# A change to a kernel

A Trainium2 kernel in raw Bass. Each change is traced through the code before it is run; then its result is given, and at the end why.

## The inputs

The reference program's inputs, by name, type and shape:

~~~text
L0_attn_hidden_states: float32 [1, 1024, 512]
L0_attn_Wq_a: float32 [512, 192]
L0_attn_q_a_ln_w: float32 [192]
L0_attn_Wq_b: float32 [192, 6144]
L0_attn_Wkv_a: float32 [512, 128]
L0_attn_kv_a_ln_w: float32 [64]
L0_attn_Wkv_b: float32 [64, 8192]
L0_attn_Wo: float32 [4096, 512]
L0_ffn_weight: float32 [512, 512]
L0_ffn_bias: float32 [512]
L0_ffn_lora_A: float32 [3, 16, 512]
L0_ffn_lora_B: float32 [3, 512, 16]
L0_ffn_lora_start_indices: int32 [4]
L1_attn_wq: float32 [512, 512]
L1_attn_bq: float32 [512]
L1_attn_wk: float32 [512, 128]
L1_attn_bk: float32 [128]
L1_attn_wv: float32 [512, 128]
L1_attn_bv: float32 [128]
L1_ffn_weight: float32 [512, 512]
L2_attn_w_q: float32 [512, 512]
L2_attn_w_k: float32 [512, 512]
L2_attn_w_v: float32 [512, 512]
L2_attn_w_o: float32 [512, 512]
L2_ffn_gate_w: float32 [1376, 512]
L2_ffn_up_w: float32 [1376, 512]
L2_ffn_down_w: float32 [512, 1376]
L2_ffn_gate_scale: float32 []
L2_ffn_up_scale: float32 []
L2_ffn_down_scale: float32 []
L3_attn_w_down: float32 [128, 512]
L3_attn_b_down: float32 [128]
L3_attn_w_up: float32 [512, 128]
L3_attn_b_up: float32 [512]
L3_attn_gate1: float32 []
L3_attn_hy_in_w: float32 [552, 128]
L3_attn_hy_conv_w: float32 [288, 1, 7]
L3_attn_hy_conv_b: float32 [288]
L3_attn_hy_dt_bias: float32 [4]
L3_attn_hy_A_log: float32 [4]
L3_attn_hy_D: float32 [4]
L3_attn_hy_fcD_w: float32 [4, 256]
L3_attn_hy_norm_w: float32 [256]
L3_attn_hy_out_w: float32 [128, 256]
L3_ffn_gate_w: float32 [8, 512]
L3_ffn_base_w: float32 [512, 512]
L3_ffn_base_b: float32 [512]
L3_ffn_lora_A: float32 [8, 16, 512]
L3_ffn_lora_B: float32 [8, 512, 16]
~~~

## The kernel

This version passes the check below. Parts that the changes do not touch are left out, as marked.

~~~python
from contextlib import ExitStack
import numpy as np
import concourse.bass as bass
from concourse import mybir
P = 128
T = 1024
NT = T // P
D = 512
KC = D // P
LN_EPS = 1e-5
ALU = mybir.AluOpType
ACT = mybir.ActivationFunctionType
# ... lines 13 to 19 left out
class Chip:
    def __init__(self, nc, ctx, consts):
# ... lines 22 to 26 left out
        self.ident = self.sb("ident", [P, P])
# ... lines 28 to 37 left out
        self.ps = ctx.enter_context(nc.psum_tensor("ps", [P, 8, 512], F32))
# ... lines 39 to 66 left out
def start(chip, x_dram):
# ... lines 68 to 70 left out
    with nc.Block() as block:
        @block.sync
        def _(sp):
# ... lines 74 to 76 left out
            sp.dma_start(chip.ident[:], chip.consts["ident"]).then_inc(s_load, 16)
# ... lines 78 to 82 left out
class Norms:
    def __init__(self, chip, residual, last, rows=None, src=None, turn_bank=None):
        self.chip, self.residual, self.last = chip, residual, last
# ... lines 86 to 90 left out
        self.order = [at for step in self.steps for at in step]
# ... lines 92 to 94 left out
        chip.spent(ln_stats=4 * N, ln_prepared=2 * N, ln_pow=N, ln_ready=N,
                   ln_moved=NT // 2 if residual else 0, ln_summed=NT if residual else 0, ln_scaled=NT,
                   ln_turned=0 if last else NT, ln_copied=0 if last else NT)
    def count(self, kind, at, each):
        return self.base[kind] + each * (self.order.index(at) + 1)
    def wait_tile(self, engine, kind, t):
        engine.wait_ge(self.chip.sem("ln_" + kind), self.base[kind] + t + 1)
    def statistics(self, dve, n, p):
        chip, nc = self.chip, self.chip.nc
# ... lines 104 to 115 left out
        pair = slice(2 * p, 2 * p + 2)
        nc.vector.tensor_scalar(chip.prepared[:, n, 1, pair], chip.moments[:, n, pair, 1], LN_EPS, None,
                                ALU.add).then_inc(s_prepared, 1)
        nc.vector.tensor_scalar(chip.prepared[:, n, 0, pair], chip.moments[:, n, pair, 0], -1.0, None,
                                ALU.mult).then_inc(s_prepared, 1)
    def add_scaled(self, dve, p):
        chip, nc = self.chip, self.chip.nc
# ... lines 123 to 133 left out
        chip, nc = self.chip, self.chip.nc
# ... lines 135 to 141 left out
    def gpsimd(self, pool):
        chip, nc = self.chip, self.chip.nc
        s_prepared, s_pow, s_ready, s_moved = (chip.sem("ln_" + n) for n in ("prepared", "pow", "ready", "moved"))
        moved = self.base["moved"]
        for n, p in self.order:
            pair = slice(2 * p, 2 * p + 2)
            pool.wait_ge(s_prepared, self.count("prepared", (n, p), 2) - 1)
            nc.gpsimd.tensor_tensor(chip.applied[:, n, 0, pair], chip.prepared[:, n, 1, pair],
# ... lines 150 to 152 left out
            if n:
                nc.gpsimd.tensor_tensor(chip.applied[:, n, 1, pair], chip.prepared[:, n, 0, pair],
                                        chip.applied[:, n, 0, pair], ALU.mult).then_inc(s_ready, 1)
                continue
            if self.last:
                nc.gpsimd.tensor_tensor(chip.spare[:], chip.prepared[:, n, 0, pair], chip.applied[:, n, 0, pair],
                                        ALU.mult).then_inc(s_moved, 1)
                pool.wait_ge(s_moved, moved + 1)
                nc.gpsimd.tensor_tensor(chip.applied[:, n, 1, pair], chip.spare[:], chip.offsets[:, pair],
                                        ALU.add).then_inc(s_ready, 1)
                pool.wait_ge(s_ready, self.count("ready", (n, p), 1))
            else:
                nc.gpsimd.tensor_tensor(chip.spare[:], chip.prepared[:, n, 0, pair], chip.applied[:, n, 0, pair],
                                        ALU.mult).then_inc(s_ready, 1)
                pool.wait_ge(s_ready, self.count("ready", (n, p), 1))
                nc.gpsimd.tensor_tensor(chip.offsets[:, pair], chip.offsets[:, pair], chip.spare[:],
# ... lines 169 to 172 left out
        chip, nc = self.chip, self.chip.nc
# ... lines 174 to 186 left out
        chip = self.chip
# ... lines 188 to 190 left out
    def tensor(self, pe):
        if self.last:
            return
        chip, nc = self.chip, self.chip.nc
        for t in range(NT):
            self.wait_tile(pe, "scaled", t)
            for c in range(KC):
                mm = nc.tensor.transpose(chip.ps[:, self.turn_bank(t), c * P:(c + 1) * P],
                                         chip.f[:, t, c * P:(c + 1) * P], chip.ident[:])
# ... lines 200 to 203 left out
        chip = self.chip
# ... lines 205 to 211 left out
    chip.normed = True
    return Norms(chip, True, chip.last, rows, src, turn_bank)
def renorm(chip, add_f, loads=None):
    if chip.normed:
        chip.normed = False
# ... lines 217 to 239 left out
        self.chip, self.name, self.mem = chip, name, ExitStack()
        self.side = chip.side
        chip.side = "right" if chip.side == "left" else "left"
# ... lines 243 to 247 left out
    def load(self, sp, dst, src):
        sp.dma_start(dst, src).then_inc(self.sem, 16)
# ... lines 250 to 270 left out
    nc, ps, yT = chip.nc, chip.ps, chip.yT
# ... lines 272 to 341 left out
def l1_ffn(chip, add_f):
    nc, ps, yT = chip.nc, chip.ps, chip.yT
# ... lines 344 to 348 left out
    with ExitStack() as mem:
# ... lines 350 to 357 left out
        with nc.Block() as block:
# ... lines 359 to 398 left out
            def _(pe):
                for o in range(KC):
                    pe.wait_ge(s_b, 2 + 6 * (o + 1))
                    for c in range(KC):
                        mm = nc.tensor.transpose(ps[:, o, c * P:(c + 1) * P], pos[:, o, c * P:(c + 1) * P],
                                                 chip.ident[:])
# ... lines 405 to 414 left out
def l2_ffn_weights(chip, a):
# ... lines 416 to 423 left out
    def loads(sp):
        for i, name in enumerate(("gs", "us", "ds")):
            sp.dma_start(w.sc[:, i:i + 1], a["l2f_" + name].partition_broadcast(P)).then_inc(w.s_s, 16)
        for i in range(3):
            cols = slice(w.cuts[i], w.cuts[i + 1])
            sp.dma_start(w.g[:, :, cols], weights_view(a["l2f_g"])[:, :, cols]).then_inc(w.s_w[i], 16)
            sp.dma_start(w.u[:, :, cols], weights_view(a["l2f_u"])[:, :, cols]).then_inc(w.s_w[i], 16)
# ... lines 431 to 434 left out
def l2_ffn(chip, add_f):
    nc, ps, yT = chip.nc, chip.ps, chip.yT
# ... lines 437 to 445 left out
    with ExitStack() as mem:
# ... lines 447 to 452 left out
        with nc.Block() as block:
            @block.tensor
            def _(pe):
                for n, (m, h) in enumerate(jobs):
                    M = P if m < FULL else REST
# ... lines 458 to 469 left out
                for t in range(NT):
                    if t >= 2:
                        pe.wait_ge(s_f, b_f + t - 1)
                    for m in range(NM):
                        M = P if m < FULL else REST
# ... lines 475 to 479 left out
            def _(act):
                act.wait_ge(s_s, 48)
                for n, (m, h) in enumerate(jobs):
                    M = P if m < FULL else REST
# ... lines 484 to 490 left out
            def _(dve):
                dve.wait_ge(s_s, 48)
                for n, (m, h) in enumerate(jobs):
                    M = P if m < FULL else REST
# ... lines 495 to 542 left out
def l3_attn(chip, add_f):
    nc, ps, yT = chip.nc, chip.ps, chip.yT
# ... lines 545 to 551 left out
    with ExitStack() as mem:
# ... lines 553 to 607 left out
        chip.spent(l3a_pe_done=2, l3a_pool_done=NT)
        for r in range(2):
            src = mid if r == 0 else u
            bp, ba, bv, bo = (chip.base("l3a_" + n) for n in ("pe_done", "act_done", "dve_done", "pool_done"))
            with nc.Block() as block:
                @block.tensor
                def _(pe):
# ... lines 615 to 638 left out
                    for t in range(NT):
                        pe.wait_ge(s_act, ba + 13 + t)
                        mm = nc.tensor.transpose(ps[:, t // 4, (t % 4) * P:(t % 4 + 1) * P], urow[:, t, :],
                                                 chip.ident[:])
# ... lines 643 to 744 left out
def l3_ffn(chip, add_f):
    nc, ps, yT = chip.nc, chip.ps, chip.yT
# ... lines 747 to 752 left out
    with ExitStack() as mem:
# ... lines 754 to 767 left out
        with nc.Block() as block:
            @block.tensor
            def _(pe):
# ... lines 771 to 776 left out
                for t in range(NT):
                    pe.wait_ge(s_lw, t + 1)
                    mm = nc.tensor.transpose(ps[:, 4 + t // 4, (t % 4) * P:(t % 4 + 1) * P], low[:, t, :],
                                             chip.ident[:])
# ... lines 781 to 849 left out
GROUPS = HEADS // GROUP
HALVES = 2
SPAN = T // HALVES
UNITS = GROUPS * HALVES
QT = NT // HALVES
STEPS = NT * 2
# ... lines 856 to 858 left out
ST_BANKS = 3
# ... lines 860 to 862 left out
TURN_STEP = STEPS - AHEAD + 2
PV_STEP = [(2 * j + 4, 2 * j + 5) for j in range(6)] + [(16, 17), (17, 18)]
OUT_STEP, TURN_OUT_STEP = 19, 21
def rows_out(chip, name, w):
    nc, ps, f, yT = chip.nc, chip.ps, chip.f, chip.yT
    s_row, b_row = chip.shared("rows", NT)
    s_t, s_c = (chip.sem(name + n) for n in ("_out_turned", "_out_copied"))
    with ExitStack() as mem:
        following = chip.next_weights()
        norms = stage_norms(chip, (s_row, b_row), lambda t: ps[:, t, :], lambda t: t)
        with nc.Block() as block:
# ... lines 874 to 879 left out
            def _(pe):
                for t in range(NT):
                    for c in range(KC):
                        mm = nc.tensor.transpose(ps[:, t, c * P:(c + 1) * P], f[:, t, c * P:(c + 1) * P], chip.ident[:])
# ... lines 884 to 895 left out
                    nc.scalar.copy(yT[:, :, t * P:(t + 1) * P],
                                   ps[:, t, :].rearrange("p (c q) -> p c q", c=KC)).then_inc(s_c, 1)
                norms.scalar(act)
            @block.gpsimd
            def _(pool):
                norms.gpsimd(pool)
            @block.vector
            def _(dve):
                for k in range(len(norms.steps)):
                    norms.vector(dve, k)
                norms.vector_end(dve)
def small_attn_weights(chip, a, name, kv_heads, rope):
    NV = kv_heads * HD
    w = Weights(chip, name)
    w.wq, w.wk, w.wv = w.sb("wq", [P, KC, D]), w.sb("wk", [P, KC, NV]), w.sb("wv", [P, KC, NV])
    if rope:
        w.bv = w.sb("bv", [P, NV])
        w.cos, w.sin = w.sb("cos", [P, T]), w.sb("sin", [P, T])
        w.bq, w.bk = w.sb("bq", [P, 4]), w.sb("bk", [P, 2])
    else:
        w.wo = w.sb("wo", [P, KC, D])
    w.transfers(8 if rope else 4)
    def loads(sp):
        w.load(sp, w.wq[:], weights_view(a[name + "_wq"]))
        w.load(sp, w.wk[:], weights_view(a[name + "_wk"]))
        w.load(sp, w.wv[:], weights_view(a[name + "_wv"]))
        if rope:
            w.load(sp, w.cos[:], a[name + "_cos"])
            w.load(sp, w.sin[:], a[name + "_sin"])
            w.load(sp, w.bq[:], a[name + "_bq"])
            w.load(sp, w.bk[0:64, :], a[name + "_bk"])
            w.load(sp, w.bv[:], a[name + "_bv"].partition_broadcast(P))
        else:
            w.load(sp, w.wo[:], weights_view(a[name + "_wo"]))
    w.loads = loads
    return w
def small_attn(chip, add_f, name, kv_heads, rope):
    nc, ps, f, yT = chip.nc, chip.ps, chip.f, chip.yT
    SCALE = float(HD) ** -0.5
    OWN_KEYS = kv_heads == HEADS
    KP = 2 if OWN_KEYS else 1
    NV = kv_heads * HD
    NP = 2 if rope else 1
    w = chip.take_ahead()
    renorm(chip, add_f)
    q_dram = nc.dram_tensor(f"{name}_q_parts", (2 * HD, HEADS, T), F32).ap()
    k_dram = nc.dram_tensor(f"{name}_k_parts", (2 * HD, kv_heads, T), F32).ap()
    with ExitStack() as mem:
        def sb(n, shape, dt=F32):
            return mem.enter_context(nc.sbuf_tensor(f"{name}_{n}", shape, dt, side=w.side))
        vext = sb("vext", [P, NT, kv_heads, 2 * HD])
        high, low = sb("high", [P, 2, NP, SPAN], F32R), sb("low", [P, 2, NP, SPAN], F32R)
        q = sb("q", [P, SLOTS, 2, T], F32R)
        k = sb("k", [P, SLOTS, KP, T], F32R)
        q_bits, k_bits = q[:].bitcast(F32), k[:].bitcast(F32)
        prob = sb("prob", [P, 4, GROUP, SPAN])
        osb = sb("osb", [P, SPAN])
        mx = sb("mx", [P, 2, 2, 2, QT, 2])
        mcol = sb("mcol", [P, 4 * QT])
        mrow = sb("mrow", [4 * QT, P], F32R)
        rden = sb("rden", [P, 2, QT, GROUP])
        if rope:
            tmp, res, ab = sb("tmp", [P, 4, SPAN]), sb("res", [P, 2, 2, SPAN]), sb("ab", [P, 2, 2, SPAN])
            s_bias, s_rot, s_pt, s_vb = (chip.sem(f"{name}_{n}") for n in ("biased", "rotated", "pool_rotated", "v_biased"))
        def by_heads(rows):
            return rows.rearrange("e h t -> h e t")
        units = []
        if rope:
            units.append((w.wk, w.bk, [0, 64], [0, 1], 64, k_dram[:, :, :]))
            for g in range(2):
                units.append((w.wq, w.bq, [(2 * i + g) * P for i in range(2)], [2 * i + g for i in range(2)], P,
                              q_dram[:, 16 * g:16 * g + 16, :]))
        else:
            for m in range(4):
                units.append((w.wk, None, [m * P], [0], P, k_dram[:, 8 * m:8 * m + 8, :]))
                units.append((w.wq, None, [m * P], [0], P, q_dram[:, 8 * m:8 * m + 8, :]))
        NU = len(units)
        NJ = 2 * NU
        JOB_PIECES = KC * NP
        UNIT_PIECES = 2 * JOB_PIECES
# ... lines 976 to 985 stand in the diff
        s_low, b_low = chip.shared("sa_qk_low", NP * NJ)
        stores = [chip.shared(f"sa_qk_stored{i}", 32 * NP * (NJ // 2)) for i in range(2)]
        s_first, b_first = chip.shared("sa_first_loaded", 16 * 8)
        LOADS = 16 * 8
        loaded = [chip.shared(f"sa_heads_loaded{i}", LOADS * len(range(i, GROUPS, SLOTS)) - (LOADS // 2 if i == 0 else 0))
                  for i in range(SLOTS)]
        placed = [chip.shared(f"sa_max_placed{i}", 64 * (UNITS // 2)) for i in range(2)]
        s_v, b_v = chip.shared("sa_v", NT)
        s_vout, b_vout = chip.shared("sa_v_out", NT)
        s_one, b_one = chip.shared("sa_ones", 2)
        s_vone, b_vone = chip.shared("sa_v_ones", 1)
        s_mm, b_mm = chip.shared("sa_max_scores", UNITS * PAIRS_OF_MAX)
        s_red, b_red = chip.shared("sa_reduced", UNITS * PAIRS_OF_MAX)
        s_neg, b_neg = chip.shared("sa_negated", UNITS)
        s_mt, b_mt = chip.shared("sa_max_turned", UNITS)
        s_mrow, b_mrow = chip.shared("sa_max_rows", UNITS)
        s_st, b_st = chip.shared("sa_scores", UNITS * STEPS)
        s_exp, b_exp = chip.shared("sa_exps", 2 * UNITS * STEPS)
        s_pv, b_pv = chip.shared("sa_pv", UNITS * NT)
        s_oev, b_oev = chip.shared("sa_o_out", UNITS)
        s_ot, b_ot = chip.shared("sa_o_turned", UNITS)
        s_rd, b_rd = chip.shared("sa_recip", UNITS)
        s_out, b_out = chip.shared("sa_o_done", UNITS)
        O = ps[:, ST_BANKS, :]
        V_BANKS = (0, 1, 2, 3) if rope else (2, 3, 0, 1)
        following = chip.next_weights() if rope else None
        def proj_bank(u, i, h):
            if rope:
                return 4 * (u % 2) + 2 * i + h
            return 2 * (u if u < 3 else (u - 3) % 2) + h
        def proj(J, i):
            u, h = divmod(J, 2)
            return ps[0:units[u][4], proj_bank(u, i, h), :]
        def wait_stored(engine, J):
            if J >= 2:
                s, b = stores[J % 2]
                engine.wait_ge(s, b + 32 * NP * (J // 2))
        max_at, turn_at = {}, {}
        ring = []
        for at in range(-1, TOTAL):
            for m in range(BEFORE) if at < 0 else [at + BEFORE]:
                if m < UNITS * PAIRS_OF_MAX:
                    max_at.setdefault(at, []).append(m)
                    ring.append(("pair", m))
                if at == -1 and m == FIRST_TURN:
                    ring.append(("turn", 0))
            if at >= 0 and at % STEPS == TURN_STEP and at // STEPS + 1 < UNITS:
                turn_at[at // STEPS + 1] = at
                ring.append(("turn", at // STEPS + 1))
            if at >= TURN_OUT_STEP and (at - TURN_OUT_STEP) % STEPS == 0:
                ring.append(("out", (at - TURN_OUT_STEP) // STEPS))
        ring.append(("out", UNITS - 1))
        ring_of = {job: r for r, job in enumerate(ring)}
        def banks(job):
            first = ST_BANKS + 1 + 2 * (ring_of[job] % RING)
            return ps[:, first:first + 2, :]
        def st(at, hf):
            return ps[:, (2 * at + hf) % ST_BANKS, :]
        def wait_bank(engine, job):
            r = ring_of[job] - RING
            if r < 0:
                if rope:
                    engine.wait_ge(s_rot, 6 * 4)
                else:
                    engine.wait_ge(s_low, b_low + 6)
                return
            kind, n = ring[r]
            if kind == "pair":
                engine.wait_ge(s_red, b_red + n + 1)
            elif kind == "out":
                engine.wait_ge(s_out, b_out + n + 1)
            else:
                engine.wait_ge(s_mrow, b_mrow + n + 1)
        def place(m):
            u, i = divmod(m, PAIRS_OF_MAX)
            p, rest = divmod(i, QT * 2)
            return u, p, rest // 2, rest % 2
        def v_rows(t):
            return ps[:, V_BANKS[t % 4], 0:NV].rearrange("p (h e) -> p h e", e=HD)
        def step_of(at):
            u, s = divmod(at, STEPS)
            return u, s // 2, s % 2
        pv_at = {}
        for u in range(UNITS):
            for j in range(NT):
                for c in range(2):
                    pv_at.setdefault(min(u * STEPS + PV_STEP[j][c], TOTAL - 1), []).append((u, j, c))
        def unit_ended(at, lag):
# ... lines 1074 to 1080 stand in the diff
                def store(J):
                    u, h = divmod(J, 2)
                    M, rows = units[u][4], units[u][5]
                    E = HD // NP
                    for i in range(NP):
                        sp.wait_ge(s_high, b_high + NP * J + i + 1)
                        sp.dma_start(by_heads(rows[E * i:E * i + E, :, SPAN * h:SPAN * h + SPAN]),
                                     high[0:M, J % 2, i, :].bitcast(F32)).then_inc(stores[J % 2][0], 16)
                        sp.wait_ge(s_low, b_low + NP * J + i + 1)
                        sp.dma_start(by_heads(rows[HD + E * i:HD + E * i + E, :, SPAN * h:SPAN * h + SPAN]),
                                     low[0:M, J % 2, i, :].bitcast(F32)).then_inc(stores[J % 2][0], 16)
                def stored(J):
                    for i in range(2):
                        s, b = stores[i]
                        sp.wait_ge(s, b + 32 * NP * ((J + 2 - i) // 2))
                def load_q(g, s, cols):
                    slot = g % SLOTS
                    for hf in range(2):
                        heads = slice(g * GROUP + hf, (g + 1) * GROUP, 2)
                        sp.dma_start(q_bits[64 * hf:64 * hf + 2 * HD, slot, :, cols], q_dram[:, heads, cols]).then_inc(s, 16)
                        sp.dma_start(q_bits[64 * hf + 2 * HD:64 * hf + 3 * HD, slot, :, cols],
                                     q_dram[0:HD, heads, cols]).then_inc(s, 16)
                def load_k(g, s):
                    slot = g % SLOTS
                    for hf in range(2):
                        heads = slice(g * GROUP + hf, (g + 1) * GROUP, 2) if OWN_KEYS else slice(g, g + 1)
                        sp.dma_start(k_bits[64 * hf:64 * hf + HD, slot, :, :], k_dram[0:HD, heads, :]).then_inc(s, 16)
                        sp.dma_start(k_bits[64 * hf + HD:64 * hf + 3 * HD, slot, :, :], k_dram[:, heads, :]).then_inc(s, 16)
                def load(g):
                    load_k(g, loaded[g % SLOTS][0])
                    load_q(g, loaded[g % SLOTS][0], slice(0, T))
                def place_max(u):
                    sp.wait_ge(s_mrow, b_mrow + u + 1)
                    g, half = divmod(u, HALVES)
                    for hf in range(2):
                        row = 64 * hf + MAX_ROW
                        for p in range(2):
                            rows = slice(QT * (2 * hf + p), QT * (2 * hf + p) + QT)
                            sp.dma_start(q_bits[row:row + 1, g % SLOTS, p, SPAN * half:SPAN * half + SPAN],
                                         mrow[rows, :].bitcast(F32)).then_inc(placed[u % 2][0], 16)
                store(0)
                store(1)
                stored(1)
                sp.wait_ge(s_one, b_one + 2)
                load_k(0, s_first)
                store(2)
                stored(2)
                load_q(0, s_first, slice(0, SPAN))
                store(3)
                stored(3)
                load_q(0, loaded[0][0], slice(SPAN, T))
                load(1)
                if rope:
                    load(2)
                    store(4)
                    place_max(0)
                    store(5)
# ... lines 1138 to 1147 stand in the diff
                    if u == 1 and following:
                        following.loads(sp)
                    place_max(u)
                    g, half = divmod(u, HALVES)
                    if half == 1 and SLOTS <= g + SLOTS - 1 < GROUPS:
                        sp.wait_ge(s_st, b_st + g * HALVES * STEPS)
                        load(g + SLOTS - 1)
            @block.gpsimd
            def _(pool):
                for hf in range(2):
                    nc.gpsimd.memset(k_bits[64 * hf + 32:64 * hf + 64, :, :, :], 1.0).then_inc(s_one, 1)
                pool.wait_ge(s_one, b_one + 2)
                nc.gpsimd.memset(vext[:, :, :, HD:2 * HD], 1.0).then_inc(s_vone, 1)
                if not rope:
                    return
                w.wait(pool)
                pool.wait_ge(s_rot, 6 * DIRECT)
                for J in range(DIRECT, NJ):
                    h, par, r = J % 2, J % 2, 6 * (J - DIRECT)
                    cols = slice(SPAN * h, SPAN * h + SPAN)
                    pool.wait_ge(s_bias, 2 * (J - DIRECT) + 2)
                    nc.gpsimd.tensor_tensor(tmp[:, 0, :], ab[:, par, 0, :], w.cos[:, cols], ALU.mult).then_inc(s_pt, 1)
                    nc.gpsimd.tensor_tensor(tmp[:, 1, :], ab[:, par, 1, :], w.sin[:, cols], ALU.mult).then_inc(s_pt, 1)
                    nc.gpsimd.tensor_tensor(tmp[:, 2, :], ab[:, par, 0, :], w.sin[:, cols], ALU.mult).then_inc(s_pt, 1)
                    nc.gpsimd.tensor_tensor(tmp[:, 3, :], ab[:, par, 1, :], w.cos[:, cols], ALU.mult).then_inc(s_pt, 1)
                    pool.wait_ge(s_high, b_high + NP * (J - 1))
                    pool.wait_ge(s_low, b_low + NP * J)
                    pool.wait_ge(s_pt, r + 4)
                    nc.gpsimd.tensor_tensor(res[:, par, 0, :], tmp[:, 0, :], tmp[:, 1, :], ALU.subtract).then_inc(s_pt, 1)
                    nc.gpsimd.tensor_tensor(res[:, par, 1, :], tmp[:, 2, :], tmp[:, 3, :], ALU.add).then_inc(s_pt, 1)
                    pool.wait_ge(s_pt, r + 6)
                    wait_stored(pool, J)
                    for i in range(NP):
                        pool.wait_ge(s_high, b_high + NP * J + i + 1)
                        nc.gpsimd.tensor_tensor(low[:, par, i, :], res[:, par, i, :], high[:, par, i, :],
                                                ALU.subtract).then_inc(s_low, 1)
                pool.wait_ge(s_vone, b_vone + 1)
                for t in range(NT):
                    pool.wait_ge(s_vout, b_vout + t + 1)
                    nc.gpsimd.tensor_tensor(vext[:, t, :, 0:HD], vext[:, t, :, 0:HD],
                                            w.bv[:].rearrange("p (h e) -> p h e", e=HD), ALU.add).then_inc(s_vb, 1)
            @block.tensor
            def _(pe):
                def project(n):
                    u, rest = divmod(n, UNIT_PIECES)
                    h, rest = divmod(rest, JOB_PIECES)
                    i, c = divmod(rest, KC)
                    wt, _, cols, _, M, _ = units[u]
                    if h == 0 and i == 0 and c == 0:
                        if rope and u == 2:
                            pe.wait_ge(s_rot, 6 * 2)
                        if not rope and u >= 3:
                            pe.wait_ge(s_low, b_low + 2 * (u - 2 if u < 5 else u - 1))
                    mm = nc.tensor.matmul(ps[0:M, proj_bank(u, i, h), :], wt[:, c, cols[i]:cols[i] + M],
                                          yT[:, c, SPAN * h:SPAN * h + SPAN], start=c == 0, stop=c == KC - 1)
                    if i == NP - 1 and c == KC - 1:
                        mm.then_inc(s_proj, 1)
                def v_product(n):
                    t, part = divmod(n, V_PIECES)
                    if part == 0:
                        if t >= 4:
                            pe.wait_ge(s_vout, b_vout + t - 3)
                        elif rope:
                            pe.wait_ge(s_bias, 4)
                        else:
                            pe.wait_ge(s_low, b_low + (NJ - 2 if t < 2 else NJ))
                    for c in range(KC // V_PIECES * part, KC // V_PIECES * (part + 1)):
                        mm = nc.tensor.matmul(ps[:, V_BANKS[t % 4], 0:NV], yT[:, c, t * P:(t + 1) * P], w.wv[:, c, :],
                                              start=c == 0, stop=c == KC - 1)
                    if part == V_PIECES - 1:
                        mm.then_inc(s_v, 1)
                def piece(n):
                    if n < QK_PIECES:
                        project(n)
                    elif n < PIECES:
                        v_product(n - QK_PIECES)
                def max_pair(m):
                    u, p, t, c = place(m)
                    g, half = divmod(u, HALVES)
                    slot, qt = g % SLOTS, half * QT + t
                    if m == 0:
                        pe.wait_ge(s_first, b_first + LOADS)
                    elif m == PAIRS_OF_MAX:
                        pe.wait_ge(loaded[0][0], loaded[0][1] + LOADS // 2)
                    elif m % (HALVES * PAIRS_OF_MAX) == 0:
                        s, b = loaded[slot]
                        pe.wait_ge(s, b + LOADS * (g // SLOTS + 1) - (LOADS // 2 if slot == 0 else 0))
                    wait_bank(pe, ("pair", m))
                    for hf in range(2):
                        rows = slice(64 * hf, 64 * hf + MAX_ROW)
                        mm = nc.tensor.matmul(banks(("pair", m))[:, hf, :], q[rows, slot, p, qt * P:(qt + 1) * P],
                                              k[rows, slot, p % KP, 512 * c:512 * c + 512], start=True, stop=True)
                    mm.then_inc(s_mm, 1)
                def max_turn(u):
                    pe.wait_ge(s_neg, b_neg + u + 1)
                    wait_bank(pe, ("turn", u))
                    nc.tensor.transpose(banks(("turn", u))[0:4 * QT, 0, 0:P], mcol[:], chip.ident[:]).then_inc(s_mt, 1)
                def scores(at):
                    u, j, p = step_of(at)
                    g, half = divmod(u, HALVES)
                    slot = g % SLOTS
                    if at % STEPS == 0:
                        s, b = placed[u % 2]
                        pe.wait_ge(s, b + 64 * (u // 2 + 1))
                    for hf in range(2):
                        rows = slice(64 * hf, 64 * hf + EXT)
                        mm = nc.tensor.matmul(st(at, hf), k[rows, slot, p % KP, j * P:(j + 1) * P],
                                              q[rows, slot, p, SPAN * half:SPAN * half + SPAN], start=True, stop=True)
                    mm.then_inc(s_st, 1)
                def pv(u, j, c):
                    g = u // HALVES
                    if j == 0 and c == 0 and u:
                        pe.wait_ge(s_oev, b_oev + u)
                    if j == 0 and c == 0 and not u:
                        if rope:
                            pe.wait_ge(s_vb, NT)
                        pe.wait_ge(s_vone, b_vone + 1)
                    pe.wait_ge(s_exp, b_exp + 2 * (u * STEPS + 2 * j + 2))
                    cut = slice(256 * c, 256 * c + 256)
                    for hh in range(GROUP):
                        mm = nc.tensor.matmul(O[32 * hh:32 * hh + 32, cut], vext[:, j, g * GROUP + hh if OWN_KEYS else g, :],
                                              prob[:, j % 4, hh, cut], start=j == 0 and c == 0,
# ... lines 1270 to 1275 stand in the diff
                    for t in range(QT):
                        mm = nc.tensor.transpose(banks(("out", n))[:, 0, t * P:(t + 1) * P], osb[:, t * P:(t + 1) * P], chip.ident[:])
                    mm.then_inc(s_ot, 1)
                w.wait(pe)
                for n in range(FIRST_PIECES):
# ... lines 1281 to 1295 stand in the diff
                        max_turn(at // STEPS + 1)
                    n = unit_ended(at, TURN_OUT_STEP)
                    if n is not None:
                        o_turn(n)
                    pe.wait_ge(s_exp, b_exp + 2 * at + 1)
                    if at + 1 < TOTAL:
                        scores(at + 1)
                    for job in pv_at.get(at, []):
                        pv(*job)
                o_turn(UNITS - 1)
            @block.scalar
            def _(act):
                def high_out(J, i):
                    M = units[J // 2][4]
                    if not rope:
                        act.wait_ge(s_proj, b_proj + J + 1)
                    elif J < DIRECT:
                        act.wait_ge(s_rot, 6 * J + (3 if i == 0 else 6))
                    else:
                        act.wait_ge(s_pt, 6 * (J - DIRECT) + 5 + i)
                    wait_stored(act, J)
                    nc.scalar.copy(high[0:M, J % 2, i, :], res[0:M, J % 2, i, :] if rope else proj(J, i)).then_inc(s_high, 1)
                def bias_out(J):
                    _, b, _, bc, _, _ = units[J // 2]
                    act.wait_ge(s_proj, b_proj + J + 1)
                    for i in range(NP):
                        nc.scalar.activation(ab[:, J % 2, i, :], proj(J, i), ACT.Identity,
                                             bias=b[:, bc[i]:bc[i] + 1]).then_inc(s_bias, 1)
                def v_out(t):
                    act.wait_ge(s_v, b_v + t + 1)
                    nc.scalar.copy(vext[:, t, :, 0:HD], v_rows(t)).then_inc(s_vout, 1)
                def max_out(u):
                    act.wait_ge(s_mt, b_mt + u + 1)
                    if u:
                        s, b = placed[(u - 1) % 2]
                        act.wait_ge(s, b + 64 * ((u - 1) // 2 + 1))
                    nc.scalar.copy(mrow[:], banks(("turn", u))[0:4 * QT, 0, 0:P]).then_inc(s_mrow, 1)
                def o_out(n):
                    act.wait_ge(s_pv, b_pv + NT * (n + 1))
                    nc.scalar.copy(osb[:], O).then_inc(s_oev, 1)
                w.wait(act)
                for J in range(DIRECT):
                    for i in range(NP):
                        high_out(J, i)
                if rope:
                    bias_out(4)
                    bias_out(5)
                    for i in range(NP):
                        high_out(4, i)
                    for t in range(NT):
                        v_out(t)
                    max_out(0)
                    for i in range(NP):
                        high_out(5, i)
                else:
                    for t in range(NT):
                        if t == 3:
                            max_out(0)
                        v_out(t)
                for at in range(TOTAL):
                    u, j, p = step_of(at)
                    act.wait_ge(s_st, b_st + at + 1)
                    used = u * NT + j - 3
                    if p == 0 and used > 0:
                        act.wait_ge(s_pv, b_pv + used)
                    for hf in range(2):
                        nc.scalar.activation(prob[:, j % 4, 2 * p + hf, :], st(at, hf), ACT.Exp,
                                             scale=SCALE).then_inc(s_exp, 1)
                        n = unit_ended(at, OUT_STEP)
                        if hf == 0 and n is not None:
                            o_out(n)
                    if at % STEPS == TURN_STEP + 1 and u + 1 < UNITS:
                        max_out(u + 1)
                o_out(UNITS - 1)
            @block.vector
            def _(dve):
                def rotate(J):
                    u, h = divmod(J, 2)
                    _, b, _, bc, M, _ = units[u]
                    cols = slice(SPAN * h, SPAN * h + SPAN)
                    def term(k, i, table):
                        nc.vector.scalar_tensor_tensor(out=tmp[0:M, k, :], in0=proj(J, i), scalar=b[0:M, bc[i]:bc[i] + 1],
                                                       in1=table[0:M, cols], op0=ALU.add, op1=ALU.mult).then_inc(s_rot, 1)
# ... lines 1379 to 1391 left out
                def low_out(J):
                    M = units[J // 2][4]
                    wait_stored(dve, J)
                    for i in range(NP):
                        dve.wait_ge(s_high, b_high + NP * J + i + 1)
                        nc.vector.tensor_tensor(low[0:M, J % 2, i, :], res[0:M, J % 2, i, :] if rope else proj(J, i),
                                                high[0:M, J % 2, i, :], ALU.subtract).then_inc(s_low, 1)
                def reduce_pair(m):
                    u, p, t, c = place(m)
                    dve.wait_ge(s_mm, b_mm + m + 1)
                    nc.vector.tensor_reduce(mx[:, u % 2, :, p, t, c], banks(("pair", m)), AX.X, ALU.max).then_inc(s_red, 1)
# ... lines 1403 to 1406 left out
                def finish(n):
                    g, half = divmod(n, HALVES)
                    dve.wait_ge(s_ot, b_ot + n + 1)
                    both = banks(("out", n))[:, 0, :].rearrange("p (t h e) -> p t h e", h=GROUP, e=2 * HD)
# ... lines 1411 to 1418 left out
                if rope:
# ... lines 1420 to 1423 left out
                for m in range(-1, BEFORE):
# ... lines 1425 to 1428 left out
                for at in range(TOTAL):
                    for m in max_at.get(at, []):
                        reduce_pair(m)
                    n = unit_ended(at, TURN_OUT_STEP)
                    if n is not None:
                        finish(n)
                finish(UNITS - 1)
    if not rope:
# ... lines 1437 to 1452 left out
    nc, ps = chip.nc, chip.ps
# ... lines 1454 to 1540 left out
def latents(chip, mem, add_f, a, qT0, qT1, kT, k_high, k_low, cext, pe_high, pe_low, pe_rest):
    nc, ps, yT = chip.nc, chip.ps, chip.yT
# ... lines 1543 to 1572 left out
    renorm(chip, add_f, loads=loads)
    chip.normed = False
    with nc.Block() as block:
        @block.tensor
        def _(pe):
# ... lines 1578 to 1586 left out
            for b in range(3):
                for t in range(NT):
                    src = kf[:, t, :] if b == 2 else qn[:, t, b * P:(b + 1) * P]
                    mm = nc.tensor.transpose(ps[:, 2 * b + t // 4, (t % 4) * P:(t % 4 + 1) * P], src, chip.ident[:])
# ... lines 1591 to 1665 left out
def mla_queries(chip, mem, a, qT0, qT1, pe_high, pe_low, pe_rest, q_dram, wo, q32, s_q, heads, cext):
    nc, ps = chip.nc, chip.ps
# ... lines 1668 to 1687 left out
    def wide(banks):
        return banks.rearrange("p b n -> p (b n)")
# ... lines 1690 to 1695 left out
    with nc.Block() as block:
        @block.sync
        def _(sp):
            def load(p):
                def ld(dst, src):
                    sp.dma_start(dst, src).then_inc(s_ld[p % SLOTS], 16)
                two = slice(2 * p, 2 * p + 2)
                ld(wqn[:, p % SLOTS], a["l0a_wqnT"][two].rearrange("h p r -> p h r"))
                ld(wk[:, p % SLOTS], a["l0a_wkT"][two].rearrange("h p r -> p h r"))
                ld(wv[:, p % SLOTS], a["l0a_wvT"][two].rearrange("h p r -> p h r"))
                ld(woh[:, p % SLOTS], a["l0a_wo"][two].rearrange("h p r -> p h r"))
# ... lines 1707 to 1734 left out
        def _(pe):
# ... lines 1736 to 1743 left out
            def project(banks, high, low, rest):
                for c in range(2):
                    cut = slice(512 * c, 512 * c + 512)
                    nc.tensor.matmul(banks[:, c, :], high, n_high[:, 0, cut], start=True, stop=False)
                    nc.tensor.matmul(banks[:, c, :], high, n_low[:, 0, cut], start=False, stop=False)
                    nc.tensor.matmul(banks[:, c, :], low, n_high[:, 0, cut], start=False, stop=False)
                    nc.tensor.matmul(banks[:, c, :], rest, n_high[:, 1, cut], start=False, stop=False)
                    mm = nc.tensor.matmul(banks[:, c, :], rest, n_low[:, 1, cut], start=False, stop=True)
# ... lines 1752 to 1755 left out
            for p in range(PAIRS):
                s = p % SLOTS
                pair = slice(P * p, P * p + P)
# ... lines 1759 to 1761 left out
                project(pe_banks(p), pe_high[:, pair], pe_low[:, pair], pe_rest[:, pair]).then_inc(s_pe, 1)
# ... lines 1763 to 1821 left out
        def _(dve):
# ... lines 1823 to 1835 left out
            for p in range(PAIRS):
# ... lines 1837 to 1852 left out
                if p == LATE + 3:
                    dve.wait_ge(s_hq, 3)
                    nc.vector.tensor_tensor(heads.c_low[:], cext[:, :, 0:heads.CV], heads.c_high[:], ALU.subtract)
                    nc.vector.tensor_copy(heads.unit[:], chip.ident[:])
                    nc.vector.tensor_copy(heads.mask[:], heads.mask16[:])
def mla_heads(chip, mem, tiles, k_high, k_low, q_dram, q32, s_q, o_dram, s_in, s_ost):
    nc, ps = chip.nc, chip.ps
# ... lines 1860 to 1879 left out
    O = ps[:, 4:6, :].rearrange("p b n -> p (b n)")
    s_ph, s_pl = (chip.sem("l0h_" + n) for n in ("exps_high", "exps_low"))
    NH = MLA_HEADS
    OV = O[0:CV, :]
# ... lines 1884 to 1887 left out
    with nc.Block() as block:
        @block.sync
        def _(sp):
            def load(n, par, early=False):
                if not early:
                    sp.wait_ge(s_low, n - 3)
                sp.dma_start(q32[:, par, :], q_dram[bass.ds(n, 1)].rearrange("h p t -> p (h t)")).then_inc(s_q[par], 16)
            def store_pair(pair, heads):
                sp.wait_ge(s_on, heads)
                sp.dma_start(o_dram[pair].rearrange("a p t -> p (a t)"), oT[:]).then_inc(s_ost, 16)
# ... lines 1898 to 1925 left out
        def _(pe):
# ... lines 1927 to 1945 left out
            def max_turn(h, par):
                pe.wait_ge(s_neg, h + 1)
                nc.tensor.transpose(bank(par, NMAX)[:, 0:P], mcol[:], chip.ident[:]).then_inc(s_mt, 1)
# ... lines 1949 to 2027 left out
        def _(act):
# ... lines 2029 to 2048 left out
            def lift(h):
                act.wait_ge(s_pv, h * NT + NT)
                nc.scalar.copy(osum[:], O[0:KV_RANK + 1, :]).then_inc(s_os, 1)
# ... lines 2052 to 2061 left out
        def _(dve):
# ... lines 2063 to 2082 left out
            def finish(h, par, pair, stored=True):
                dve.wait_ge(s_rb, h * 16 + 16)
                if par == 0 and stored:
                    dve.wait_ge(s_ost, pair * 16)
# ... lines 2087 to 2092 left out
            finish(0, 0, 0, stored=False)
# ... lines 2094 to 2106 left out
def program(nc, a, out):
    with ExitStack() as ctx:
        chip = Chip(nc, ctx, a)
        chip.out = out
# ... lines 2111 to 2119 left out
        for layer, following in zip(LAYERS, LAYERS[1:] + (None,)):
# ... lines 2121 to 2126 left out
            if layer == "L1_attn":
                small_attn(chip, add_f, "l1a", kv_heads=8, rope=True)
            if layer == "L1_ffn":
                l1_ffn(chip, add_f)
            if layer == "L2_attn":
                small_attn(chip, add_f, "l2a", kv_heads=HEADS, rope=False)
# ... lines 2133 to 2143 left out
def kernel(**inputs):
# ... lines 2145 to 2149 left out
    h = {"x": g["L0_attn_hidden_states"], "ident": _np.eye(P, dtype=_np.float32)}
    if "L0_ffn" in LAYERS:
        h.update(l0f_w=g["L0_ffn_weight"].T, l0f_bias=g["L0_ffn_bias"],
                 l0f_a=g["L0_ffn_lora_A"].reshape(48, D).T,
                 l0f_b=g["L0_ffn_lora_B"].transpose(0, 2, 1).reshape(48, D),
                 l0f_starts=g["L0_ffn_lora_start_indices"],
                 l0f_want=(_np.arange(48) // 16 + 2).astype(_np.float32).reshape(48, 1))
    if "L1_ffn" in LAYERS:
        h.update(l1f_w=g["L1_ffn_weight"])
    if "L2_ffn" in LAYERS:
        h.update(l2f_g=g["L2_ffn_gate_w"].T, l2f_u=g["L2_ffn_up_w"].T, l2f_dn=g["L2_ffn_down_w"].T,
                 l2f_gs=g["L2_ffn_gate_scale"].reshape(1), l2f_us=g["L2_ffn_up_scale"].reshape(1),
                 l2f_ds=g["L2_ffn_down_scale"].reshape(1))
    if "L3_attn" in LAYERS:
        p = "L3_attn_"
        h.update(l3a_wd=g[p + "w_down"].T, l3a_bd=g[p + "b_down"], l3a_wu=g[p + "w_up"].T, l3a_bu=g[p + "b_up"],
                 l3a_gate=g[p + "gate1"].reshape(1), l3a_in=g[p + "hy_in_w"].T,
                 l3a_cw=g[p + "hy_conv_w"][:, 0, 6].reshape(-1, 1), l3a_cb=g[p + "hy_conv_b"].reshape(-1, 1),
                 l3a_d=g[p + "hy_D"], l3a_fc=g[p + "hy_fcD_w"].T, l3a_nw=g[p + "hy_norm_w"].reshape(-1, 1),
                 l3a_out=g[p + "hy_out_w"].T)
    if "L3_ffn" in LAYERS:
        h.update(l3f_g=g["L3_ffn_gate_w"].T, l3f_w=g["L3_ffn_base_w"].T, l3f_bias=g["L3_ffn_base_b"],
                 l3f_a=g["L3_ffn_lora_A"].reshape(P, D).T,
                 l3f_b=g["L3_ffn_lora_B"].transpose(0, 2, 1).reshape(P, D),
                 l3f_iota=_np.arange(8, dtype=_np.float32))
    import ml_dtypes as _ml
    h.update(ident16=_np.eye(P).astype(_ml.bfloat16))
# ... lines 2177 to 2179 left out
        h.update(l1a_wq=g[p + "wq"].reshape(D, HEADS, 2, 8).transpose(0, 2, 1, 3).reshape(D, D),
                 l1a_bq=g[p + "bq"].reshape(HEADS, 2, 8).transpose(1, 0, 2).reshape(4, P).T,
                 l1a_wk=g[p + "wk"].reshape(D, 8, 2, 8).transpose(0, 2, 1, 3).reshape(D, P),
                 l1a_bk=g[p + "bk"].reshape(8, 2, 8).transpose(1, 0, 2).reshape(2, 64).T,
                 l1a_wv=g[p + "wv"], l1a_bv=g[p + "bv"],
                 l1a_cos=_np.tile(cos, (16, 1)), l1a_sin=_np.tile(sin, (16, 1)))
    if "L2_attn" in LAYERS:
        p = "L2_attn_"
        h.update(l2a_wq=g[p + "w_q"].T, l2a_wk=g[p + "w_k"].T, l2a_wv=g[p + "w_v"].T, l2a_wo=g[p + "w_o"].T)
# ... lines 2189 to 2198 left out
        h.update(l0a_wa=_np.concatenate([g[p + "Wq_a"], wkva[:, :KV_RANK], wkva[:, KV_RANK:][:, turn]], 1),
                 l0a_wkv=g[p + "kv_a_ln_w"], l0a_wqn=q_scale,
                 l0a_cos_t=cos.T.reshape(NT, P, HALF).transpose(1, 0, 2),
                 l0a_sin_t=sin.T.reshape(NT, P, HALF).transpose(1, 0, 2),
                 l0a_cosT=_np.concatenate([cos, cos]), l0a_sinT=_np.concatenate([-sin, sin]),
                 l0a_mask=_np.triu(_np.full((P, P), -1e30), 1).astype(_ml.bfloat16),
# ... lines 2205 to 2219 left out
~~~

## The check

Each version is built for the chip and then run in the instruction-level simulator with its race detector on. The run must end, and the outputs must be finite and agree with the reference within bounds. A version can fail by a data race, a semaphore race, a deadlock, NaN or inf, wrong values, a read of memory that it has not written, or a refusal by the build. The simulator fills memory that was never written with NaN and refuses most reads of bytes that still belong to an earlier tile.

## Change 1, to the kernel above

~~~diff
--- before.py
+++ after.py
@@ -976,10 +976,13 @@
         V_PIECES = 1 if rope else KC
         QK_PIECES = UNIT_PIECES * NU
         PIECES = QK_PIECES + V_PIECES * NT
-        FIRST_PIECES, EACH = (38, 1) if rope else (24, 3)
+        FIRST_PIECES = 38 if rope else 36
         DIRECT = 4 if rope else NJ
         TOTAL = UNITS * STEPS
         BEFORE = PAIRS_OF_MAX + AHEAD
+        BETWEEN = 18 if rope else BEFORE
+        upto = [FIRST_PIECES + -(-(PIECES - FIRST_PIECES) * min(m, BETWEEN) // BETWEEN) for m in range(BEFORE + 1)]
+        TAIL = TOTAL - STEPS
         FIRST_TURN = PAIRS_OF_MAX + 1
         s_proj, b_proj = chip.shared("sa_qk", NJ)
         s_high, b_high = chip.shared("sa_qk_high", NP * NJ)
@@ -1074,7 +1077,7 @@
             u, off = divmod(at - lag, STEPS)
             return u if off == 0 and 0 <= u < UNITS else None
         def after_pair(piece):
-            return max(-1, -(-(piece + 1 - FIRST_PIECES) // EACH) - 1)
+            return -1 if piece < FIRST_PIECES else min(m for m in range(BEFORE) if piece < upto[m + 1])
         with nc.Block() as block:
             @block.sync
             def _(sp):
@@ -1138,10 +1141,10 @@
                 else:
                     for J in range(4, 8):
                         store(J)
-                    stored(7)
-                    load(2)
                     for J in range(8, NJ):
                         store(J)
+                    stored(NJ - 1)
+                    load(2)
                     place_max(0)
                 stored(NJ - 1)
                 for u in range(1, UNITS):
@@ -1270,6 +1273,8 @@
                                               stop=j == NT - 1 and c == 1)
                     if c == 1:
                         mm.then_inc(s_pv, 1)
+                def idle(to, cols):
+                    nc.tensor.matmul(to[:, 512 - cols:512], chip.ident[:], chip.x[:, 0, 0:cols], start=True, stop=True)
                 def o_turn(n):
                     pe.wait_ge(s_oev, b_oev + n + 1)
                     wait_bank(pe, ("out", n))
@@ -1281,15 +1286,21 @@
                     piece(n)
                 for m in range(BEFORE):
                     max_pair(m)
-                    for n in range(FIRST_PIECES + EACH * m, FIRST_PIECES + EACH * m + EACH):
+                    for n in range(upto[m], upto[m + 1]):
                         piece(n)
                     if m == FIRST_TURN:
                         max_turn(0)
-                for n in range(FIRST_PIECES + EACH * BEFORE, PIECES):
-                    piece(n)
+                    if m >= BETWEEN:
+                        idle(O, 256)
                 pe.wait_ge(s_vout, b_vout + NT)
                 scores(0)
                 for at in range(TOTAL):
+                    if at < PV_STEP[0][0]:
+                        idle(O, 256)
+                    if at == TAIL:
+                        wait_bank(pe, ("out", UNITS - 1))
+                    if at >= TAIL:
+                        idle(banks(("out", UNITS - 1))[:, 1, :], 128)
                     for m in max_at.get(at, []):
                         max_pair(m)
                     if turn_at.get(at // STEPS + 1) == at and at % STEPS == TURN_STEP:
~~~

### Trace

1. Hunks in order.
 - Hunk 1: `FIRST_PIECES` becomes 36 for the non-rope call and stays 38 for rope. `EACH` goes; `BETWEEN`, `upto` and `TAIL` come.
 - Hunk 2: `after_pair` is computed from `upto`.
 - Hunk 3: in the non-rope SP stream, `load(2)` moves behind all stores.
 - Hunk 4: new `idle(to, cols)`, a PE matmul of `chip.ident` and `chip.x` into the last `cols` columns of a bank.
 - Hunk 5: the PE loop takes pieces by `upto`. `idle(O, 256)` runs for m >= BETWEEN and for at < 4. From `TAIL`, a `wait_bank` and then idles go into the second bank of job ("out", 15).

2. Sizes. HEADS=32, GROUP=4, UNITS=16, STEPS=16, TOTAL=256, PAIRS_OF_MAX=16.
 - Rope: NU=3, JOB_PIECES=8, QK_PIECES=48, PIECES=56.
 - Non-rope: NU=8, JOB_PIECES=4, QK_PIECES=64, V_PIECES=4, PIECES=96.
 - `AHEAD` is not printed. `TURN_STEP = STEPS - AHEAD + 2`, and `at % STEPS == TURN_STEP + 1` must occur, so AHEAD >= 4 and BEFORE >= 20. The old 24+3*BEFORE=96 suggests BEFORE=24.

3. Does `upto` issue each piece once? `-(-(A) * m // B)` is a ceiling.
 - Rope: A=18, B=18, so upto[m]=38+m until 56 at m=18, flat after. Piece 55 is issued at m=17, as before.
 - Non-rope with BEFORE=24: upto = 36, 39, 41, 44, ..., 96.
 - `after_pair(p)` gives the m with upto[m] <= p < upto[m+1], which is the PE order. For p <= PIECES-1 the `min` is never empty. The DVE lines that call it are left out. The counting is consistent.

4. Can the projection order of the non-rope call deadlock?
 - Pieces 24..31 (unit 3, banks 0,1) wait `s_low` 2. Pieces 32..35 (job 8, bank 2) wait 4, the end of unit 1, which used banks 2,3.
 - Jobs 4..8 need high/low slots freed by `store(J)`. SP reaches those stores without waiting on any maximum.
 - Piece 40 (unit 5) waits 8: job 7 ends at piece 31, m=-1.
 - Piece 48 (unit 6, m=4) waits 10: job 9 ends at piece 39, m=1.
 - Piece 56 (unit 7, m=8) waits 12: job 11 ends at 47, m=4.
 - Piece 64 (m=11) waits 14: job 13 ends at 55, m=7.
 - Each prerequisite precedes its consumer in both streams. No cycle here.

5. ACT does `max_out(0)` after v_out 0..2, and PE reaches `max_turn(0)` after m=17. Which V piece has PE passed by then? With BEFORE=24, upto[18]=81, so the last is piece 80, t=4, waiting `s_vout` for 1. With BEFORE=20, upto[18]=90, t=6, waiting for 3, which ACT has supplied. Only t=7 (piece 92) would need the fourth copy, and it is not reached.

6. Moved `load(2)`. Group 2 uses heads 8..11, written by jobs 4..7. `stored(NJ - 1)` covers every store, a stronger wait. The first use is pair 64, well after BEFORE; `place_max(0)` comes later but needs only `s_mrow`. PE's `scores(0)` waits for placement, and the stores up to 15 need pieces up to 63, issued by m=10. It closes.

7. Operands of `idle`. `chip.ident` is [P,P] F32, loaded in `start`. The output is 256 or 128 fp32 columns in one bank, legal for TensorE. The declaration and writers of `chip.x` are left out, so its dtype and contents rest on unseen lines; no printed line inside this block writes it.

8. Tail idles. The last ring entries are ("turn", 15), ("out", 14), ("out", 15); with AHEAD=8 the turn is at 234 and out 14 at 245.
 - `wait_bank(pe, ("out", 15))` therefore waits `s_mrow` for 16. ACT does `max_out(15)` right after step 235 (239 at AHEAD=4), before 240, so the wait can be met.
 - The second bank of that pair was last read by DVE for an earlier pair job of the same parity, already covered through the ring. `finish(15)` reads `[:, 0, :]`, the other bank. Out 14 has the other ring slot. This place is clean.

9. `idle(O, 256)` for at < 4. O is `ps[:, 3, :]`. Before it, `pe.wait_ge(s_vout, b_vout + NT)` shows that all V copies are finished, and the first `pv` runs at step 4 on the same queue with `start` on its first matmul. In unit 0 nothing else reads bank 3 meanwhile, since `st` uses banks 0..2. Clean as well.

10. `idle(O, 256)` inside the m loop: who else is in bank 3? Non-rope has BETWEEN = BEFORE, so it never runs there. In rope it runs at m=18. There `V_BANKS = (0, 1, 2, 3)`, so t=3 and t=7 land in bank 3, columns 0..127.
 - Piece 55 is `v_product(7)`, issued at m=17, then `.then_inc(s_v, 1)`.
 - ACT's `v_out(7)` waits `s_v` 8 and copies `v_rows(7)` out of bank 3, incrementing `s_vout`.
 - PE then does `max_turn(0)`, `max_pair(18)`, and `idle(O, 256)` into bank 3, columns 256..511.

11. Does any wait put `v_out(7)` before that idle?
 - `v_product(7)` waited `s_vout` for 4 only, that is v_out(3).
 - `max_turn(0)` waits `s_neg` 1, the negated maxima of pairs 0..15, and ring entry 16, a pair reduction.
 - Ring: pair 17 is index 17, turn 0 is 18, pair 18 is 19. `wait_bank(("pair", 18))` waits for index 17: `s_red` 18, a DVE reduction of banks that have nothing to do with V.
 - The first wait that implies v_out(7) is at `max_pair(19)`, index 20, on turn 0: `s_mrow` 1, from `max_out(0)`, which ACT issues after all eight `v_out`. That comes after the m=18 idle.
 - The wait on `s_vout` for NT also stands after the loop.
 
 So a PE write and an ACT read of bank 3, all quadrants, are unordered. The columns are disjoint, but the Trainium skill's PSUM page says TensorE write against ScalarE read in one bank and quadrant raises PSUM_COLLISION whether or not the bytes overlap, and asks for guards by bank.

12. Would the collision be masked by time? ACT's copy is short and PE first runs a pair and waits for a reduction, so the accesses may seldom overlap, but no semaphore enforces it. A detector working from order reports it; one judging by bytes alone would not.

13. Weighing. Counting, deadlock and tail checks close. The fault left is in the first small attention call (l1a, rope): at m=18, `idle(O, 256)` writes bank 3 with no order against `v_out(7)` reading it. The old PE loop touched only banks 4..7 there. Values would stay right, since columns 256..511 are never read before `pv` overwrites them. The forecast is a race report for a PSUM bank conflict; the doubt is whether disjoint columns of one bank count.

Verdict before the run: it fails with a data race (chance of passing: 33 in 100).

### Result

The version failed with a data race.

~~~text
PsumBankConflict: PSUM bank conflict (core 0): PE WRITE(ps) and the earlier Activation READ(ps) both use PSUM bank 3, partitions 0-31, and nothing orders them: the earlier instruction is Activation instruction #804 and engine PE is only synchronized with Activation instructions through #800.
Prior Instruction I-8002 : ACT TensorCopy wait:S[sa_v]>=8 out=[dt.float32@l1a_vext_set+1792:[[2048, 128], [32, 8], [1, 16]]] in=[dt.float32@ps_set+1536:[[4096, 128], [1, 128]]]  update:S[sa_v_out]++1
Current Instruction I-4984 :  PE Matmult out=[dt.float32@ps_set+1792:[[4096, 128], [1, 256]]] in=[dt.float32@x_set:[[4096, 128], [1, 256]], dt.float32@ident_set:[[128, 128], [1, 128]]] start_tensor_calc=True stop_tensor_calc=True tile_size=(128, 128) tile_position=(0, 0) 
~~~

## Trying a fix

Step 11 found it: Activation #804 is `v_out(7)` (`l1a_vext_set+1792`, t=7), and PE, synchronized through #800, `v_out(3)`, writes `ps_set+1792` in bank 3. The `idle` under `m >= BETWEEN` needs `s_vout` at NT first; the other idles have their waits.

~~~diff
--- before.py
+++ after.py
@@ -1292,4 +1292,5 @@
                         max_turn(0)
                     if m >= BETWEEN:
+                        pe.wait_ge(s_vout, b_vout + NT)
                         idle(O, 256)
                 pe.wait_ge(s_vout, b_vout + NT)
~~~

The count NT on `s_vout` is reached only with `v_out(7)`, so every early idle follows the last ACT read of bank 3. Piece 55 is issued at m=17, and ACT reaches all eight copies before `max_out(0)`, so no cycle appears: nothing before `v_out(7)` needs PE beyond that piece. The remaining risk is a second fault in the l2a order or the tail idles, partly behind left-out lines; the traced waits there close. Chance of passing: 88 in 100.

The patched version passed the check.

The run confirms that the m=18 `idle` was the fault and that the other hunks pass with it mended; the patched version was not run on a chip. The patch cures it. "the last ACT read of bank 3" is too wide: `o_out` reads `O` later, so it is the last V copy. Only the m=18 idle gains an order, as `max_pair(19)` waits for `max_out(0)` anyway; starting at `m > BETWEEN` would also do.

## Why change 1 failed

The rule is the checker's and the Trainium skill's PSUM page's: accesses of two engines to one bank and quadrant need an order, disjoint columns included. Before the change PE's next write to bank 3 after the V products was the first `pv`, behind the wait for all eight copies that precedes `scores(0)`. On a chip an overlap in time raises PSUM_COLLISION and mostly gives the reader wrong data, so where the two accesses meet in time a chip would be harmed too (not run).

The trace in hindsight. The forecast was right, and step 11 decided it: its three waits recount correctly.

Step 13 is false in "Values would stay right": by the PSUM page a colliding read mostly returns wrong data, so `vext` itself could be spoiled.

The result settles the doubt of steps 12 and 13, since the checker works by bank and by order. It also shows `x_set` read as float32, which step 7 left open. Step 2's BEFORE=24 and step 8's AHEAD=8 are guesses from left-out constants; the m=18 finding needs only BEFORE above 18. The pass of the patched version bears out the trace's reading that the counting, the moved `load(2)` and the later idles hold, though no run tested each hunk alone.

To carry over. When a matmul is added into a PSUM bank, list every other engine's reads and writes of that bank in the quadrants the matmul writes, whatever the columns, and find the wait that orders each of them with it; a wait for an earlier reuse of the bank (here `s_vout` at 4) does not cover a later read.
